# A change to a kernel

A Trainium2 kernel in raw Bass. Each change is traced through the code before it is run; then its result is given, and at the end why.

## The inputs

From the reference program:

~~~python
kernel_name = 'mk_gnn_preln_d2_gnn_r32_90ce99'
~~~

The reference program's inputs, by name, type and shape:

~~~text
x: float32 [3125, 128]
src: int32 [53125]
dst: int32 [53125]
edge_attr_64: float32 [53125, 64]
edge_weight: float32 [53125]
L0_gnn_W_lin: float32 [128, 128]
L0_gnn_b_lin: float32 [128]
L0_gnn_W_edge: float32 [64, 128]
L0_gnn_b_edge: float32 [128]
L1_gnn_W1: float32 [128, 128]
L1_gnn_b1: float32 [128]
L1_gnn_W2: float32 [128, 128]
L1_gnn_b2: float32 [128]
~~~

## The kernel

This version passes the check below. Parts that the changes do not touch are left out, as marked.

~~~python
from contextlib import ExitStack
import concourse.bass as bass
from concourse import mybir
F32 = mybir.dt.float32
BF16 = mybir.dt.bfloat16
I32 = mybir.dt.int32
ALU = mybir.AluOpType
ACT = mybir.ActivationFunctionType
P = 128
BANK = 512
def build_graph_layers(nc, x, src, dst, edge_attr, edge_weight, W_lin, b_lin, W_edge, b_edge,
                       W1, b1, W2, b2, out):
    N, D = x.shape
    E, DE = edge_attr.shape
    T = -(-N // P)
    NP = T * P
    NR = N - (T - 1) * P
    C = -(-E // P)
    ER = E - (C - 1) * P
    K = 4
    PL = C // K
    LROW = K * P
    LR = E - (PL - 1) * LROW
    DX = DE + 2
# ... lines 25 to 27 left out
    TC = T + 1
# ... lines 29 to 32 left out
    STG = 4
    NSTG = 4
    UNIT = STG * NSTG
    UNITS = C // UNIT
# ... lines 37 to 40 left out
    with ExitStack() as ctx:
        def sb(name, shape, dt=F32):
            return ctx.enter_context(nc.sbuf_tensor(name, shape, dt))
        def sem(name):
            return ctx.enter_context(nc.semaphore(name))
# ... lines 46 to 53 left out
        arena = sb("arena", [P, 4 * NP])
        rows = arena[:, :].rearrange("p (a m n) -> p a m n", a=2, m=2)
        wslot = arena[:, :].rearrange("p (k n) -> p k n", k=4)
        iota_n = arena[:, 0:NP]
        onehot = arena[:, NP:3 * NP].rearrange("p (k n) -> p k n", k=2)
# ... lines 59 to 64 stand in the diff
        metaP = sb("metaP", [P, 3, C])
        edge_acc = sb("edge_acc", [P, T, DX])
        last_row = sb("last_row", [P, NR])
        ohd = sb("ohd", [P, 4, P])
        ohs = sb("ohs", [P, 4, P])
# ... lines 70 to 72 left out
        iotaF = sb("iotaF", [P, P])
        iotaD = sb("iotaD", [P, P])
        pcol = sb("pcol", [P, 1])
        ident = sb("ident", [P, P])
        identB = sb("identB", [P, P], BF16)
        triB = sb("triB", [P, P], BF16)
        pick = sb("pick", [P, 2 * T - 1], BF16)
        spread = sb("spread", [T, T, P], BF16)
        zeros = sb("zeros", [P, BANK])
        ones_col = sb("ones_col", [P, 1])
        listI = sb("listI", [P, 2, LROW + 1], I32)
        listF = sb("listF", [P, 3, LROW])
        scratch = sb("scratch", [P, 9 * C])
        ti = scratch[:, 0:3 * C].bitcast(I32).rearrange("p (k c) -> p k c", k=3)
        tf = scratch[:, 3 * C:9 * C].rearrange("p (k c) -> p k c", k=6)
        parts = [scratch[:, q * (NP // 2):(q + 1) * (NP // 2)].bitcast(BF16) for q in range(2)]
        parts.append(sumT[:, 0:NP // 2].bitcast(BF16))
        shiB = sb("shiB", [P, C], BF16)
        dhiB = sb("dhiB", [P, C], BF16)
        cumB = sb("cumB", [T, C], BF16)
        before = sb("before", [P, C])
# ... lines 94 to 99 stand in the diff
        bufF = sb("bufF", [1, T])
        bufI = sb("bufI", [1, T], I32)
        unitF = sb("unitF", [1, T])
        unitI = sb("unitI", [1, T + 1], I32)
        flagI = sb("flagI", [1, 1], I32)
        slotF = sb("slotF", [P, 2, 3])
        slotI = sb("slotI", [P, 2, 1], I32)
# ... lines 107 to 126 left out
        acc = psum("acc", [P, 8 * BANK])
# ... lines 128 to 136 left out
        pos_ready = sem("pos_ready")
        meta_kept = sem("meta_kept")
        lists_taken = sem("lists_taken")
        edge_w_t = sem("edge_w_t")
        first_part = sem("first_part")
        rest_ready = sem("rest_ready")
        second_part = sem("second_part")
        ln_shift = sem("ln_shift")
# ... lines 145 to 151 stand in the diff
        hi_ready = sem("hi_ready")
        oh_src_ready = sem("oh_src_ready")
        oh_dst_ready = sem("oh_dst_ready")
        tot_done = sem("tot_done")
        cum_ready = sem("cum_ready")
        rank_done = sem("rank_done")
        rank_taken = sem("rank_taken")
# ... lines 159 to 178 left out
        stage_in = [sem(f"stage_in{k}") for k in range(NSTG)]
        scattered = [sem(f"scattered{k}") for k in range(NSTG)]
# ... lines 181 to 189 left out
        parts_ready = sem("parts_ready")
# ... lines 191 to 206 left out
        deg_safe = sem("deg_safe")
        deg_sqrt = sem("deg_sqrt")
        out_done = sem("out_done")
        dve_chain = sem("dve_chain")
        fast_chain = sem("fast_chain")
# ... lines 212 to 218 stand in the diff
        STORES = 4
        EDGE_ADDS = (4, 8, 12, 16, 20)
        FROM = 3
        ADD = 1
        PIECES = 6 * 2 * 3
        def pieces_at(j):
            twos = PIECES - (TC - FROM)
            first = max(0, j - FROM) + min(max(0, j - FROM), twos)
            return list(range(first, first + (1 if j - FROM >= twos else 2))) if j >= FROM else []
# ... lines 228 to 255 left out
        def _(sp):
            full = (PL - 1) * LROW
            def load_rows(to, a, done):
# ... lines 259 to 261 left out
                sp.dma_start(to[PL - 1:PL, 0:LR], a[full:E].rearrange("(p n) -> p n", p=1)).then_inc(done, 16)
# ... lines 263 to 278 left out
            sp.dma_start(b1s[:, :], b1.rearrange("(a d) -> a d", a=1).broadcast_to([P, D])).then_inc(weights_in, 16)
            sp.dma_start(b2s[:, :], b2.rearrange("(a d) -> a d", a=1).broadcast_to([P, D])).then_inc(weights_in, 16)
            def stage_edges(unit, k):
                row = unit * (UNIT * P) + k * (STG * P)
                sp.dma_start(stage[:, k, :, 0:DE],
                             edge_attr[bass.ds(row, STG * P), :].rearrange("(c p) f -> p c f", p=P)).then_inc(stage_in[k], 16)
            def stage_meta(unit, k):
                sp.dma_start(stage[:, k, :, DE:ROW],
                             metaX[:, bass.ds(unit * UNIT + k * STG, STG), :]).then_inc(stage_in[k], 16)
            for k in range(NSTG):
                stage_edges(0, k)
            sp.wait_ge(pos_ready, 1)
            for k in range(NSTG):
                stage_meta(0, k)
            for n in range(FIRST):
                for k in range(NSTG):
# ... lines 295 to 300 stand in the diff
                    if last:
                        at = (C - STG) * P
                        sp.dma_start(stage[:, k, 0:STG - 1, 0:DE],
                                     edge_attr[at:(C - 1) * P, :].rearrange("(c p) f -> p c f", p=P)).then_inc(stage_in[k], 16)
                        sp.dma_start(stage[0:ER, k, STG - 1, 0:DE], edge_attr[(C - 1) * P:E, :]).then_inc(stage_in[k], 16)
# ... lines 306 to 308 left out
                def refill(n, ks):
                    for k in ks:
                        sp.wait_ge(scattered[k], n * (16 * STG) + 16 * STG)
                        stage_load(n + 1, k)
                def next_units(first, end):
                    with sp.If(first < end):
                        with sp.Fori(first, end) as n:
                            refill(n, range(NSTG))
                def unit(t):
# ... lines 318 to 324 stand in the diff
                def tile_records(t, par):
                    first, end = unit(t), unit(t + 1)
                    with sp.If(first < end):
                        next_units(first, end - 1)
                        held = sp.value_load(heldI[0:1, bass.ds(t, 1)], min_val=1, max_val=NSTG)
                        for k in range(NSTG):
# ... lines 331 to 339 left out
                ends = [sp.value_load(tailI[0:1, q:q + 1], min_val=1, max_val=2 * NSTG) for q in range(2)]
                for n in range(2 * NSTG):
                    k = n % NSTG
                    sp.wait_ge(scattered[k], (UNITS - 1 + n // NSTG) * 16 * STG)
                    if n < NSTG:
                        stage_load(UNITS - 1, k, last=(k == NSTG - 1))
                    for q, end in enumerate(ends):
# ... lines 347 to 350 left out
                sp.wait_ge(sum_done, 1)
                for r in range(2):
                    def load_weights(q, c):
                        k = slot_of(r, c)
                        sp.wait_ge(w_used, q * 4 + (c + 1 + r * T))
# ... lines 356 to 362 stand in the diff
                with sp.Fori(0, HALF - 1) as i:
                    for k in range(2):
                        sp.wait_ge(chunk_done, 2 * i + k + 1)
                        sp.dma_start(erow[:, k, 0:DE], edge_attr[bass.ds(i * (2 * P) + k * P, P), :]).then_inc(erow_in[k], 16)
                sp.wait_ge(chunk_done, C - 1)
# ... lines 368 to 376 left out
            for g in range(NB):
                sp.wait_ge(rows_done, 2 * NB + g + 1)
                lo, hi = group(g)[0], group(g)[-1] + 1
                if hi == T:
                    sp.dma_start(out[(T - 1) * P:N, :], z_sb[0:NR, T - 1, :]).then_inc(out_done, 16)
                else:
                    sp.dma_start(out[lo * P:hi * P, :].rearrange("(t p) f -> p t f", p=P), z_sb[:, lo:hi, :]).then_inc(out_done, 16)
            sp.wait_ge(out_done, 16 * NB)
        @block.gpsimd
        def _(pool):
            tail = LEAD // 32 * 32
            pool.memset(listI[tail:P, 0, LR:LROW + 1], -1).then_inc(list_pads, 1)
            pool.memset(listI[tail:P, 1, LR:LROW + 1], N - 1).then_inc(list_pads, 1)
            pool.memset(listF[tail:P, 2, LR:LROW], 0.0).then_inc(list_pads, 1)
            pool.wait_ge(list_pads, 3)
            pool.iota(iotaF[:, :], [[1, P]], base=0, channel_multiplier=0,
                      allow_small_or_imprecise_dtypes=True).then_inc(pool_consts, 1)
            pool.iota(pcol[:, :], [[0, 1]], base=0, channel_multiplier=1,
                      allow_small_or_imprecise_dtypes=True).then_inc(pool_consts, 1)
            pool.memset(rec[:, 1, :, :], 0.0).then_inc(rec_zero, 1)
# ... lines 397 to 418 stand in the diff
                        for c in range(STG):
                            scatter(k, c)
                for k in range(NSTG):
                    pool.wait_ge(stage_in[k], UNITS * 32 + (16 if k == NSTG - 1 else 0))
                    for c in range(STG):
                        scatter(k, c, ER if k == NSTG - 1 and c == STG - 1 else P)
            with pool.Else():
# ... lines 426 to 428 left out
                for r in range(3):
                    pool.wait_ge(table_out, 16 * (r + 1))
                    with pool.Fori(0, HALF) as i:
                        for k in range(2):
                            pool.wait_ge(idx_ready, 2 * i + k + 1 + r * C)
                            pool.wait_ge(msg_ready, 2 * i + k + 1 + r * C)
                            pool.sem_inc(pool_turn, 1)
                            pool.indirect_dma_start(
                                out=gath[:, k, :], out_offset=None, in_=table[:, :],
# ... lines 438 to 454 stand in the diff
            act.wait_ge(ln_var, 1)
            act.activation(std[:, :], std[:, :], ACT.Sqrt).then_inc(ln_std, 1)
            act.wait_ge(ln_shift, 1)
            for t in range(T):
                ins = act.activation(z_sb[:, t, :], x_sb[:, t, :], ACT.Relu, bias=shift[:, t:t + 1], scale=rstd[:, t:t + 1])
            ins.then_inc(z_ready, 1)
            def copy_sums(r, dstT, n):
                for b, (lo, hi) in enumerate(banks):
                    act.wait_ge(sum_done, r * NB + b + 1)
                    act.activation(dstT[0:n, lo:hi], acc[0:n, lo:hi], ACT.Copy).then_inc(sum_copied, 1)
            fast = sorted_fits(act)
            with act.If(fast):
                def weigh(tt, u):
# ... lines 468 to 470 left out
                    act.wait_ge(ohd_ready, tt * (2 * TC) + u + 1)
                    act.activation(ohw[:, s, :], ohs[:, s, :], ACT.Copy,
                                   scale=rec[:, (u // TC) % 2, j, DE + 1:DE + 2]).then_inc(ohw_ready, 1)
                AHEAD = 2
                def take_last(t):
                    act.wait_ge(last_added, t)
                    act.activation(last_row[:, :], work[0][:, 3 * P:3 * P + NR], ACT.Copy).then_inc(last_taken, 1)
                def store_row(tt, par, q):
                    if q == 0:
                        act.wait_ge(row_ready, tt * 2 + (par + 1))
                    cols = slice(q * N // STORES, (q + 1) * N // STORES)
                    act.dma_start(wmat[bass.ds(tt * (2 * P) + par * P, P), cols], rows[:, par, 1, cols]).then_inc(w_out[par], 16)
                def tile(tt, par):
# ... lines 484 to 486 left out
                    for j in range(TC):
# ... lines 488 to 498 left out
                        act.wait_ge(built, tt * (2 * TC) + (u + 5))
                        if j == 4 and not first:
                            take_last(tt * 2 + par)
                        if j == TC - 1:
                            act.activation(second[:, par, 0:2 * P], work[j % 2][:, 0:2 * P], ACT.Copy).then_inc(rec_free, 1)
                            act.activation(second[:, par, 2 * P:2 * P + DX], work[j % 2][:, 2 * P:2 * P + DX],
                                           ACT.Copy).then_inc(evac, 1)
# ... lines 506 to 509 left out
                        act.activation(edge_row[:, par, j, :], work[j % 2][:, 2 * P:2 * P + DX], ACT.Copy).then_inc(evac, 1)
                rows_z = z_sb[:, :, :].rearrange("p t f -> p (t f)")
                act.wait_ge(z_ready, 1)
                for q in range(PIECE):
                    at = slice(q * NP // PIECE, (q + 1) * NP // PIECE)
                    act.activation(parts[0][:, at], rows_z[:, at], ACT.Copy).then_inc(first_part, 1)
                for q in range(PIECE):
                    at = slice(q * NP // PIECE, (q + 1) * NP // PIECE)
                    act.wait_ge(rest_ready, q + 1)
                    act.activation(parts[1][:, at], rows_z[:, at], ACT.Copy).then_inc(second_part, 1)
                act.sem_inc(rec_free, 2)
# ... lines 521 to 528 left out
                for g, (lo, hi) in enumerate(banks):
                    if g < NB - 1:
                        act.activation(sumT[:, lo:hi], acc[:, lo:hi], ACT.Copy).then_inc(sum_copied, 1)
                    act.wait_ge(edge_t, g + 1)
                    act.activation(edgeT[0:DX, lo:hi], work[g % 2][0:DX, 0:hi - lo], ACT.Copy).then_inc(sum_copied, 1)
                    if g == 1:
                        act.wait_ge(w_out[0], 16 * STORES * (T // 2 + 1))
                        act.sem_inc(w_stored, 1)
                act.wait_ge(sum_copied, 2 * NB - 1)
                act.sem_inc(sum_copied, 1)
# ... lines 539 to 564 left out
        def _(pe):
            def turn_list(f):
                for k in range(K):
                    mm = pe.transpose(acc[:, (4 + f) * BANK + k * PL:(4 + f) * BANK + (k + 1) * PL],
                                      listF[0:PL, f, k * P:(k + 1) * P], ident[0:PL, 0:PL])
                return mm
            pe.wait_ge(ident_set, 1)
            pe.wait_ge(lists_f, 2)
            turn_list(0)
            turn_list(1).then_inc(lists_t, 1)
# ... lines 575 to 601 stand in the diff
            pe.wait_ge(pairs_copied, 1)
            for g in range(G):
                mm = pe.matmul(acc[0:T, 4 * BANK:4 * BANK + T], ident[0:G * T, g * T:(g + 1) * T],
                               cnt[0:G * T, g * T:(g + 1) * T], start=(g == 0), stop=(g == G - 1))
            mm.then_inc(count_done, 1)
            pe.wait_ge(rowsum_ready, 1)
            pe.matmul(acc[0:1, 6 * BANK:6 * BANK + T], rowsum[:, :], upto[:, :], start=True,
                      stop=True).then_inc(cum_done, 1)
            pe.wait_ge(bad_ready, 1)
            pe.matmul(acc[0:1, 6 * BANK + 64:6 * BANK + 65], bad[:, 2:3], ones_col[:, :], start=True, stop=True).then_inc(bad_done, 1)
            def clear_sums(n, bs):
                for lo, hi in bs:
                    pe.matmul(acc[0:n, lo:hi], zeros[:, 0:n], zeros[:, 0:hi - lo], start=True, stop=False,
                              skip_group_check=True)
            def chunk_sums(r):
                n = DX if r == 0 else P
                clear_sums(n, banks)
                with pe.Fori(0, HALF) as i:
                    for k in range(2):
# ... lines 621 to 628 left out
                        for lo, hi in banks:
                            mm = pe.matmul(acc[0:n, lo:hi], lhs, onehot[:, k, lo:hi], start=False, stop=False,
                                           skip_group_check=True)
                        mm.then_inc(chunk_done, 1)
                if r >= 2:
                    for t in range(T):
                        mm = pe.matmul(acc[:, t * P:(t + 1) * P], z_sb[:, t, :], ident[:, :], start=False,
                                       stop=False, skip_group_check=True)
                else:
                    mm = pe.matmul(acc[0:n, NP - P:NP], zeros[:, 0:n], zeros[:, 0:P], start=False, stop=False,
                                   skip_group_check=True)
                mm.then_inc(sum_done, 1)
                pe.wait_ge(sum_done, r * NB + 1)
                pe.sem_inc(sum_done, NB - 1)
            def project(r, g):
                for t in group(g):
                    cols = slice(t * P, (t + 1) * P)
                    mm = pe.matmul(acc[:, cols], sumT[:, cols], (wl, w1, w2)[r][:, :], start=True, stop=(r > 0))
                    if r == 0:
                        mm = pe.matmul(acc[:, cols], edgeT[0:DX, cols], we[0:DX, :], start=False, stop=True)
                mm.then_inc(proj_done, 1)
            fast = sorted_fits(pe)
            with pe.If(fast):
# ... lines 652 to 658 stand in the diff
                    lo = n // 3 * (BANK // 2)
                    hi = lo + BANK // 2
                    return pe.matmul(acc[:, lo:hi], parts[n % 3][:, bass.ds(t * P, P)], upper_half(rows[:, par, 0, lo:hi]),
                                     start=False, stop=False, skip_group_check=True)
                def sum_row_last(t, par):
                    for q in range(3):
                        mm = pe.matmul(work[0][:, 3 * P:3 * P + NR], parts[q][:, bass.ds(t * P, P)],
                                       upper_half(rows[:, par, 0, 6 * BANK:N]), start=(q == 0), stop=(q == 2),
                                       skip_group_check=True)
                    return mm
                def chunk(tt, par, j):
                    u = par * TC + j
                    s, b = u % 4, work[j % 2]
                    if j in WEIGHED:
                        pe.wait_ge(ohd_ready, tt * (2 * TC) + (u + 1))
                    else:
                        pe.wait_ge(ohw_ready, tt * (2 * BY_ACT) + (par * BY_ACT + j + 1 - sum(w < j for w in WEIGHED)))
# ... lines 676 to 681 stand in the diff
                            mm.then_inc(row_summed, 1)
                    if not isinstance(tt, int) or tt * 2 * TC + u >= 2:
                        pe.wait_ge(evac, tt * (2 * TC) + (u - 1))
                    if j == 4 and not (isinstance(tt, int) and tt == 0 and par == 0):
                        sum_row_last(tt * 2 + (par - 1), 1 - par)
                    n = nodes_of(j)
                    pe.matmul(b[:, 0:n], upper_half(ohd[:, s, :]), upper_half(ohs[:, s, 0:n]), start=True, stop=True,
                              skip_group_check=True)
                    for piece in pieces[1:]:
                        sum_row(tt * 2 + (par - 1), 1 - par, piece)
                    pe.matmul(b[:, P:P + n], ohd[:, s, :], ohw[:, s, 0:n], start=True, stop=(j < TC - 1),
                              skip_group_check=True)
                    if j == TC - 1:
                        pe.matmul(b[:, P:2 * P], identB[:, :], identB[:, :], start=False, stop=True, skip_group_check=True)
                    pe.matmul(b[:, 2 * P:2 * P + DX], ohs[:, s, :], rec[:, par, j, 0:DX], start=True, stop=True,
                              skip_group_check=True).then_inc(built, 1)
# ... lines 698 to 703 left out
                pe.wait_ge(evac, T * TC)
                sum_row_last(T - 1, 0).then_inc(row_summed, 1)
                pe.wait_ge(row_summed, T + 2)
                pe.sem_inc(sum_done, 2 * NB)
                pe.sem_inc(w_used, 4)
                pe.wait_ge(weights_in, 16 * 8)
                pe.wait_ge(bias_sum, 1)
                def turn_edges(g):
                    if g >= 2:
                        pe.wait_ge(sum_copied, 2 * g - 2)
                    for t in group(g):
                        mm = pe.transpose(work[g % 2][0:DX, (t % 4) * P:(t % 4 + 1) * P], edge_acc[:, t, :], ident[:, :])
                    mm.then_inc(edge_t, 1)
# ... lines 717 to 724 left out
            with pe.Else():
# ... lines 726 to 729 left out
                for t in range(T):
                    mm = pe.matmul(acc[:, 7 * BANK + t:7 * BANK + t + 1], edgeT[0:DX, t * P:(t + 1) * P], sel[0:DX, :],
                                   start=True, stop=True)
                mm.then_inc(deg_done, 1)
# ... lines 734 to 737 left out
            for r in range(1, 3):
                with pe.If(fast):
                    def weigh_tile(q, c):
# ... lines 741 to 744 left out
                        for b, (lo, hi) in enumerate(banks):
                            hi = min(hi, N)
# ... lines 747 to 749 left out
                            mm = pe.matmul(acc[:, lo:hi], hslot[:, k, :], wslot[:, k, lo:hi], start=first,
                                           stop=False, skip_group_check=True)
                            if isinstance(q, int) and t == T - 1:
                                mm.then_inc(sum_done, 1)
                        if not (isinstance(q, int) and t == T - 1):
                            mm.then_inc(w_used, 1)
                        else:
                            pe.wait_ge(sum_done, (r + 2) * NB)
                            pe.sem_inc(w_used, 1)
# ... lines 759 to 767 left out
        def _(dve):
            def chained(done):
                count = [0]
                def link(ins):
                    count[0] += 1
                    ins.then_inc(done, 1)
                    dve.wait_ge(done, count[0])
                return link
            link, link_fast, link_general = chained(dve_chain), chained(fast_chain), chained(general_chain)
            def wide(col):
                return col.unsqueeze(2).broadcast_to([P, T, D])
            def variances():
                dve.tensor_scalar(std[:, :], mv[:, :, 1], EPS, None, ALU.add).then_inc(ln_var, 1)
            dve.wait_ge(pool_consts, 2)
            dve.tensor_scalar(ident[:, :], iotaF[:, :], pcol[:, :], None, ALU.is_equal).then_inc(ident_set, 1)
            dve.tensor_scalar(identB[:, :], iotaF[:, :], pcol[:, :], None, ALU.is_equal)
            dve.tensor_scalar(triB[:, :], iotaF[:, :], pcol[:, :], None, ALU.is_gt)
            dve.tensor_scalar(pick[:, :], iotaF[:, 0:2 * T - 1], float(T - 1), None, ALU.is_equal)
# ... lines 786 to 866 stand in the diff
            for t in range(T):
                last = dve.bn_stats(stats[:, t, :], x_sb[:, t, :])
            link(last)
            for t in range(T):
                last = dve.bn_aggr(mv[:, t, :], stats[:, t, :])
            link(last)
# ... lines 873 to 875 left out
            dve.scalar_tensor_tensor(out=shift[:, :], in0=mv[:, :, 0], scalar=-1.0, in1=rstd[:, :],
                                     op0=ALU.mult, op1=ALU.mult).then_inc(ln_shift, 1)
            dve.wait_ge(pairs_done, 1)
            dve.tensor_copy(cnt[0:G * T, :], acc[0:G * T, 5 * BANK:5 * BANK + G * T]).then_inc(pairs_copied, 1)
            dve.wait_ge(count_done, 1)
            dve.tensor_reduce(rowsum[:, :], acc[0:T, 4 * BANK:4 * BANK + T], mybir.AxisListType.X, ALU.add).then_inc(rowsum_ready, 1)
            link(dve.scalar_tensor_tensor(out=cnt[0:T, 0:T], in0=ident[0:T, 0:T], scalar=-float(P),
                                          in1=acc[0:T, 4 * BANK:4 * BANK + T], op0=ALU.mult, op1=ALU.add))
            link(dve.tensor_reduce(bad[0:T, 1:2], cnt[0:T, 0:T], mybir.AxisListType.X, ALU.max))
            link(dve.tensor_scalar(bad[0:T, 1:2], bad[0:T, 1:2], -float(P), 0.0, ALU.add, ALU.max))
            link(dve.tensor_tensor(bad[:, 2:3], bad[:, 0:1], bad[:, 1:2], ALU.add))
# ... lines 887 to 893 stand in the diff
            dve.tensor_scalar(unitI[:, 1:T + 1], unitI[:, 1:T + 1], (UNIT * P).bit_length() - 1, None, ALU.arith_shift_right)
            link(dve.tensor_scalar(bufI[:, :], bufI[:, :], (STG * P).bit_length() - 1, None, ALU.arith_shift_right))
            dve.tensor_scalar(tailI[:, :], bufI[:, T - 3:T - 1], -(UNITS - 2) * NSTG, 1, ALU.add, ALU.max)
            link(dve.scalar_tensor_tensor(out=heldI[:, :], in0=unitI[:, 1:T + 1], scalar=-float(NSTG), in1=bufI[:, :],
                                          op0=ALU.mult, op1=ALU.add))
            dve.tensor_scalar(heldI[:, :], heldI[:, :], NSTG, 1, ALU.add, ALU.max)
            link(dve.tensor_scalar(unitF[:, 0:1], unitI[:, T - 3:T - 2], float(UNITS - 2), None, ALU.is_gt))
            link(dve.tensor_tensor(bad[0:1, 2:3], bad[0:1, 2:3], unitF[:, 0:1], ALU.add))
            dve.tensor_tensor(bad[:, 2:3], bad[:, 2:3], bad[:, 3:4], ALU.add).then_inc(bad_ready, 1)
            dve.wait_ge(bad_done, 1)
            dve.tensor_scalar(flagI[:, :], acc[0:1, 6 * BANK + 64:6 * BANK + 65], 0.0, None, ALU.is_equal).then_inc(flag_ready, 1)
            dve.wait_ge(weights_in, 16 * 8)
            dve.tensor_tensor(we[DE:DE + 1, :], we[DE:DE + 1, :], be[DE:DE + 1, :], ALU.add).then_inc(bias_sum, 1)
            def take_slots(n, i, k):
                dve.tensor_copy(slotF[:, k, :], metaP[:, :, bass.ds(2 * i + k, 1)].rearrange("p f a -> p (f a)")).then_inc(ew_ready, 1)
            def one_hot(k):
                dve.tensor_scalar(onehot[:, k, :], iota_n, slotF[:, k, 0:1], None, ALU.is_equal).then_inc(oh_ready, 1)
            def weigh_rows(r):
                with dve.Fori(0, HALF) as i:
                    for k in range(2):
# ... lines 914 to 916 left out
                        dve.tensor_copy(slotI[:, k, :], metaP[:, 1, bass.ds(2 * i + k, 1)]).then_inc(idx_ready, 1)
                        dve.wait_ge(ew_ready, n + (r + 1) * C)
                        one_hot(k)
                        dve.wait_ge(gath_in[k], i * 16 + 16 + r * HALF * 16)
                        dve.tensor_scalar(msg[:, k, :], gath[:, k, :], ones_col[:, :] if r == 0 else slotF[:, k, 2:3],
# ... lines 922 to 927 stand in the diff
                for q in range(PIECE):
                    at = slice(q * NP // PIECE, (q + 1) * NP // PIECE)
                    dve.wait_ge(first_part, q + 1)
                    dve.tensor_tensor(rowsF[:, at], rowsF[:, at], parts[0][:, at], ALU.subtract).then_inc(rest_ready, 1)
                for q in range(PIECE):
                    at = slice(q * NP // PIECE, (q + 1) * NP // PIECE)
                    dve.wait_ge(second_part, q + 1)
                    last = dve.tensor_tensor(parts[2][:, at], rowsF[:, at], parts[1][:, at], ALU.subtract)
                last.then_inc(parts_ready, 1)
                dve.sem_inc(edge_added, 2)
                dve.sem_inc(last_added, 1)
                def one_hots(tt, u):
                    par, j, s = (u // TC) % 2, u % TC, u % 4
                    r = rec[:, par, j, :]
                    if j == 0:
                        dve.wait_ge(rec_in[par], tt * 16 + (16 + 16 * (u // (2 * TC))))
                    dve.wait_ge(built, tt * (2 * TC) + (u + 1))
# ... lines 945 to 964 left out
                def add_second(t, par):
                    dve.wait_ge(evac, t * TC + TC)
                    at = rows[:, par, :, bass.ds(t * P, P)]
                    dve.tensor_tensor(at, at, second[:, par, 0:2 * P].rearrange("p (m n) -> p m n", m=2),
                                      ALU.add).then_inc(row_ready, 1)
                    at = edge_acc[:, bass.ds(t, 1), :].rearrange("p a f -> p (a f)")
                    dve.wait_ge(edge_added, t + 2)
                    dve.tensor_tensor(at, at, second[:, par, 2 * P:2 * P + DX], ALU.add).then_inc(second_added, 1)
# ... lines 973 to 1008 left out
            def proj(g):
                lo, hi = banks[g]
# ... lines 1011 to 1013 left out
            for g in range(NB + 1):
# ... lines 1015 to 1018 left out
                if g:
                    dve.wait_ge(rows_done, g)
                    for t in group(g - 1):
                        last = dve.bn_stats(stats[:, t, :], x_sb[:, t, :])
# ... lines 1023 to 1028 left out
            for t in group(NB - 1):
                last = dve.bn_aggr(mv[:, t, :], stats[:, t, :])
# ... lines 1031 to 1046 left out
            def scale_back(r, g):
                dve.wait_ge(proj_done, r * NB + g + 1)
                for t in group(g):
                    last = dve.scalar_tensor_tensor(out=z_sb[:, t, :], in0=acc[:, t * P:(t + 1) * P], scalar=dinv[:, t:t + 1],
# ... lines 1051 to 1079 left out
~~~

## The check

Each version is built for the chip and then run in the instruction-level simulator with its race detector on. The run must end, and the outputs must be finite and agree with the reference within bounds. A version can fail by a data race, a semaphore race, a deadlock, NaN or inf, wrong values, a read of memory that it has not written, or a refusal by the build. The simulator fills memory that was never written with NaN and refuses most reads of bytes that still belong to an earlier tile.

## Change 1, to the kernel above

~~~diff
--- before.py
+++ after.py
@@ -59,6 +59,7 @@
         arena_b = arena[:, :].bitcast(BF16)
         oh_src = arena_b[:, 0:T * C].rearrange("p (j c) -> p j c", j=T)
         oh_dst = arena_b[:, T * C:2 * T * C]
+        dst_by_chunk = oh_dst.rearrange("p (c t) -> p c t", t=T)
         rec = sb("rec", [P, 2, TC, REC])
         stage = sb("stage", [P, NSTG, STG, ROW])
         metaX = sb("metaX", [P, C, MX])
@@ -94,6 +95,9 @@
         bad = sb("bad", [P, 4])
         cnt = sb("cnt", [P, 5 * T])
         rowsum = sb("rowsum", [T, 1])
+        carry = sb("carry", [T, 1])
+        far = sb("far", [P, 1])
+        iotaB = sb("iotaB", [P, T], BF16)
         upto = sb("upto", [T, T])
         heldI = sb("heldI", [1, T], I32)
         tailI = sb("tailI", [1, 2], I32)
@@ -145,7 +149,9 @@
         ident_set = sem("ident_set")
         pool_consts = sem("pool_consts")
         consts = sem("consts")
-        zeros_out = sem("zeros_out")
+        spread_set = sem("spread_set")
+        zeros_first = sem("zeros_first")
+        zeros_rest = sem("zeros_rest")
         bias_sum = sem("bias_sum")
         lists_f = sem("lists_f")
         lists_t = sem("lists_t")
@@ -212,7 +218,13 @@
         general_chain = sem("general_chain")
         pool_turn = sem("pool_turn")
         HALF = C // 2
-        FIRST = 1
+        FIRST = 3
+        EARLY = (FIRST + 1) * UNIT
+        PARTS = ((0, EARLY), (EARLY, C))
+        ZFIRST = 8
+        G = 5
+        PAIRS = [(c, min(C, c + 20 * G)) for c in range(0, C - 20, 20 * G)]
+        PAIRS[-1] = (PAIRS[-1][0], C)
         PIECE = 5
         WEIGHED = range(2, TC, 3)
         BY_ACT = TC - len(WEIGHED)
@@ -295,6 +307,7 @@
                     sp.wait_ge(scattered[k], (n + 1) * 16 * STG)
                     stage_edges(n + 1, k)
                     stage_meta(n + 1, k)
+            sp.wait_ge(pos_ready, 2)
             fast = sorted_fits(sp)
             with sp.If(fast):
                 def stage_load(unit, k, last=False):
@@ -318,7 +331,8 @@
                     return sp.value_load(unitI[0:1, bass.ds(t, 1)], min_val=0, max_val=UNITS - 2)
                 def load_records(t, par):
                     if par:
-                        sp.wait_ge(zeros_out, 16 * T)
+                        sp.wait_ge(zeros_first, 16 * ZFIRST)
+                        sp.wait_ge(zeros_rest, 16 * (T - ZFIRST))
                     sp.wait_ge(rec_free, t + 1)
                     at = records[bass.ds(t * (P * TC), P * TC), :].rearrange("(p j) r -> p j r", p=P)
                     sp.dma_start(rec[:, par, :, :], at).then_inc(rec_in[par], 16)
@@ -356,7 +370,8 @@
                         sp.dma_start(wslot[:, k, 0:N], wmat[bass.ds(q * (4 * P) + c * P, P), :]).then_inc(w_in[k], 16)
                     weight_tiles(sp, load_weights)
             with sp.Else():
-                sp.wait_ge(zeros_out, 16 * T)
+                sp.wait_ge(zeros_first, 16 * ZFIRST)
+                sp.wait_ge(zeros_rest, 16 * (T - ZFIRST))
                 for k in range(NSTG):
                     sp.wait_ge(stage_in[k], 32 * (FIRST + 1))
                 sp.wait_ge(gen_consts, 2)
@@ -397,22 +412,22 @@
             pool.memset(x_sb[:, T - 1, :], 0.0).then_inc(pads_set, 1)
             pool.memset(we[:, :], 0.0).then_inc(pads_set, 1)
             pool.memset(ones_col[:, :], 1.0).then_inc(pool_consts, 1)
-            pool.memset(zeros[:, :], 0.0).then_inc(pool_consts, 1)
             pool.memset(metaX[:, :, 0], 1.0).then_inc(pool_consts, 1)
-            pool.memset(edge_acc[:, :, :], 0.0).then_inc(pool_consts, 1)
             def scatter(k, c, n=P):
                 pool.indirect_dma_start(
                     out=records[:, :], out_offset=bass.IndirectOffsetOnAxis(
                         ap=stage[0:n, k, c, REC:ROW].bitcast(I32), axis=0),
                     in_=stage[0:n, k, c, 0:REC], in_offset=None).then_inc(scattered[k], 16)
-            pool.wait_ge(zeros_out, 16 * T)
-            for k in range(NSTG):
-                pool.wait_ge(stage_in[k], 32)
-                for c in range(STG):
-                    scatter(k, c)
+            pool.wait_ge(zeros_first, 16 * ZFIRST)
+            for n in range(FIRST):
+                for k in range(NSTG):
+                    pool.wait_ge(stage_in[k], n * 32 + 32)
+                    for c in range(STG):
+                        scatter(k, c)
             fast = sorted_fits(pool)
             with pool.If(fast):
-                with pool.Fori(1, UNITS - 1) as n:
+                pool.wait_ge(zeros_rest, 16 * (T - ZFIRST))
+                with pool.Fori(FIRST, UNITS - 1) as n:
                     for k in range(NSTG):
                         pool.wait_ge(stage_in[k], n * 32 + 32)
                         pool.sem_inc(pool_turn, 1)
@@ -438,17 +453,19 @@
                                 in_offset=bass.IndirectOffsetOnAxis(ap=slotI[:, k, :], axis=0)).then_inc(gath_in[k], 16)
         @block.scalar
         def _(act):
+            act.wait_ge(ident_set, 1)
+            act.activation(spread[:, :, :], ident[0:T, 0:T].unsqueeze(2).broadcast_to([T, T, P]), ACT.Copy).then_inc(spread_set, 1)
             act.wait_ge(rec_zero, 1)
             for t in range(T):
                 act.dma_start(records[t * P * TC:(t + 1) * P * TC, :].rearrange("(p j) r -> p j r", p=P),
-                              rec[:, 1, :, :]).then_inc(zeros_out, 16)
+                              rec[:, 1, :, :]).then_inc(zeros_first if t < ZFIRST else zeros_rest, 16)
             def keep_list(f):
                 act.activation(metaP[:, f, :].rearrange("p (l k) -> p l k", k=K),
                                acc[:, (4 + f) * BANK:(4 + f) * BANK + K * PL].rearrange("p (k l) -> p l k", k=K), ACT.Copy)
-            act.wait_ge(lists_taken, 1)
+            act.wait_ge(lists_taken, 3)
             for f in range(2):
                 keep_list(f)
-            act.wait_ge(lists_taken, 2)
+            act.wait_ge(lists_taken, 4)
             act.activation(metaP[:, 2, :].rearrange("p (l k) -> p l k", k=K),
                            acc[:, 6 * BANK:6 * BANK + K * PL].rearrange("p (k l) -> p l k", k=K),
                            ACT.Copy).then_inc(meta_kept, 1)
@@ -575,27 +592,28 @@
             pe.wait_ge(edge_w_in, 16 * 3)
             turn_list(2).then_inc(edge_w_t, 1)
             pe.wait_ge(consts, 1)
-            pe.wait_ge(pool_consts, 6)
-            tot = acc[0:T, 7 * BANK:7 * BANK + C]
-            for j in range(T):
-                pe.wait_ge(oh_src_ready, j + 1)
-                mm = pe.matmul(tot, pick[:, T - 1 - j:2 * T - 1 - j], oh_src[:, j, :], start=(j == 0), stop=(j == T - 1))
-            mm.then_inc(tot_done, 1)
-            pe.wait_ge(cum_ready, 1)
-            for j in range(T):
-                if j >= 4:
-                    pe.wait_ge(rank_taken, j - 3)
-                o = acc[:, (j % 4) * BANK:(j % 4) * BANK + C]
-                pe.matmul(o, triB[:, :], oh_src[:, j, :], start=True, stop=False)
-                pe.matmul(o, spread[:, j, :], cumB[:, :], start=False, stop=True).then_inc(rank_done, 1)
-            G = 5
+            pe.wait_ge(spread_set, 1)
+            for q, (lo, hi) in enumerate(PARTS):
+                tot = acc[0:T, 7 * BANK + lo:7 * BANK + hi]
+                for j in range(T):
+                    pe.wait_ge(oh_src_ready, q * T + j + 1)
+                    mm = pe.matmul(tot, pick[:, T - 1 - j:2 * T - 1 - j], oh_src[:, j, lo:hi], start=(j == 0), stop=(j == T - 1))
+                mm.then_inc(tot_done, 1)
+                pe.wait_ge(cum_ready, q + 1)
+                for j in range(T):
+                    if q * T + j >= 4:
+                        pe.wait_ge(rank_taken, q * T + j - 3)
+                    o = acc[:, (j % 4) * BANK:(j % 4) * BANK + hi - lo]
+                    pe.matmul(o, triB[:, :], oh_src[:, j, lo:hi], start=True, stop=False)
+                    pe.matmul(o, spread[:, j, :], cumB[:, lo:hi], start=False, stop=True).then_inc(rank_done, 1)
             pairs = acc[0:G * T, 5 * BANK:5 * BANK + G * T].rearrange("p (c j) -> p c j", c=G)
             src_by_chunk = oh_src.rearrange("p j c -> p c j")
-            pe.wait_ge(oh_dst_ready, 1)
             pe.wait_ge(meta_kept, 1)
-            for q in range(C // G):
-                pe.matmul(pairs, oh_dst[:, q * G * T:(q + 1) * G * T], src_by_chunk[:, q * G:(q + 1) * G, :],
-                          start=(q == 0), stop=False, skip_group_check=True)
+            for n, (lo, hi) in enumerate(PAIRS):
+                pe.wait_ge(oh_dst_ready, n + 1)
+                for c in range(lo, hi - G + 1, G):
+                    pe.matmul(pairs, oh_dst[:, c * T:(c + G) * T], src_by_chunk[:, c:c + G, :],
+                              start=(c == 0), stop=False, skip_group_check=True)
             mm = pe.matmul(pairs[0:T, 0, :], oh_dst[:, (C - 1) * T:C * T], src_by_chunk[:, C - 1, :],
                            start=False, stop=True, skip_group_check=True)
             mm.then_inc(pairs_done, 1)
@@ -652,7 +670,6 @@
                 pe.sem_inc(built, 4)
                 pe.sem_inc(row_summed, 2)
                 clear_sums(P, banks[:6])
-                pe.wait_ge(parts_ready, 1)
                 def sum_row(t, par, n):
                     if n == 0:
                         pe.wait_ge(row_ready, t + 1)
@@ -676,6 +693,8 @@
                     pieces = []
                     if not (isinstance(tt, int) and tt == 0 and par == 0):
                         pieces = pieces_at(j)
+                    if isinstance(tt, int) and tt == 0 and par == 1 and j == FROM:
+                        pe.wait_ge(parts_ready, 1)
                     for n in pieces[:1]:
                         mm = sum_row(tt * 2 + (par - 1), 1 - par, n)
                         if n == PIECES - 1:
@@ -786,81 +805,89 @@
             dve.tensor_scalar(upto[:, :], iotaF[0:T, 0:T], pcol[0:T, :], None, ALU.is_ge)
             dve.tensor_scalar(sel[:, :], pcol[:, :], float(DE + 1), None, ALU.is_equal)
             dve.tensor_scalar(iotaD[:, :], iotaF[:, :], 1.0, None, ALU.add)
+            dve.tensor_copy(iotaB[:, :], iotaF[:, 0:T])
+            dve.memset(zeros[:, :], 0.0)
+            dve.memset(carry[:, :], 0.0).then_inc(consts, 1)
             dve.wait_ge(lists_in, 16 * 6)
             for f in range(2):
                 dve.tensor_copy(listF[0:PL, f, :], listI[0:PL, f, 0:LROW]).then_inc(lists_f, 1)
-            dve.tensor_scalar(spread[:, :, :], iotaF[0:T, 0:T].unsqueeze(2).broadcast_to([T, T, P]), pcol[0:T, :], None,
-                              ALU.is_equal).then_inc(consts, 1)
-            dve.wait_ge(lists_t, 1)
             S_HI, D_HI, WR, POS, S_LO, D_LO = range(6)
-            for f in range(2):
-                last = dve.tensor_copy(ti[:, f, :].rearrange("p (l k) -> p l k", k=K),
-                                       acc[:, (4 + f) * BANK:(4 + f) * BANK + K * PL].rearrange("p (k l) -> p l k", k=K))
-            link(last)
-            dve.sem_inc(lists_taken, 1)
-            dve.tensor_scalar(ti[:, 2, :], ti[:, 0, :], 7, None, ALU.arith_shift_right)
-            link(dve.tensor_scalar(listI[:, 0, 0:C], ti[:, 1, :], 7, None, ALU.arith_shift_right))
-            dve.tensor_copy(shiB[:, :], ti[:, 2, :])
-            dve.tensor_copy(dhiB[:, :], listI[:, 0, 0:C])
-            dve.tensor_copy(tf[:, S_HI, :], ti[:, 2, :]).then_inc(hi_ready, 1)
-            dve.tensor_copy(tf[:, D_HI, :], listI[:, 0, 0:C]).then_inc(hi_ready, 1)
-            dve.wait_ge(hi_ready, 2)
-            for j in range(T):
-                dve.tensor_scalar(oh_src[:, j, :], shiB[:, :], float(j), None, ALU.is_equal).then_inc(oh_src_ready, 1)
-            dve.wait_ge(pool_consts, 6)
-            dve.tensor_scalar(ti[:, 0, :], ti[:, 0, :], P - 1, None, ALU.bitwise_and)
-            dve.tensor_scalar(ti[:, 1, :], ti[:, 1, :], P - 1, None, ALU.bitwise_and)
-            dve.tensor_tensor(tf[:, D_LO, :], tf[:, S_HI, :], tf[:, D_HI, :], ALU.is_equal)
-            dve.tensor_scalar(tf[:, WR, :], tf[:, S_HI, :], -1.0 / P, T / P, ALU.mult, ALU.add)
-            link(dve.scalar_tensor_tensor(out=tf[:, S_HI, :], in0=tf[:, D_HI, :], scalar=float(P * TC), in1=tf[:, S_HI, :],
-                                          op0=ALU.mult, op1=ALU.add))
-            dve.tensor_tensor(tf[:, D_LO, :], tf[:, D_LO, :], tf[:, WR, :], ALU.mult)
-            dve.tensor_scalar(metaX[:, :, 3], ti[:, 1, :], 1.0, None, ALU.add)
-            dve.tensor_copy(metaX[:, :, 2], ti[:, 0, :])
-            dve.wait_ge(edge_w_t, 1)
-            link(dve.tensor_copy(metaX[:, :, 1].rearrange("p (l k) -> p l k", k=K),
-                                 acc[:, 6 * BANK:6 * BANK + K * PL].rearrange("p (k l) -> p l k", k=K)))
-            dve.sem_inc(lists_taken, 1)
-            earlier = [before[:, :], tf[:, S_LO, :]]
-            for e in earlier:
-                last = dve.memset(e, 0.0)
-            link(last)
-            tot = acc[0:T, 7 * BANK:7 * BANK + C]
-            dve.wait_ge(tot_done, 1)
-            link(dve.tensor_copy(tf[0:T, POS, :], tot))
-            link(dve.tensor_tensor_scan(tf[0:T, WR, :], ones_col[0:T, :].broadcast_to([T, C]),
-                                        tf[0:T, POS, :], 0.0, ALU.mult, ALU.add))
-            link(dve.tensor_tensor(tf[0:T, WR, :], tf[0:T, WR, :], tf[0:T, POS, :], ALU.subtract))
-            link(dve.tensor_copy(ti[0:T, 2, :], tf[0:T, WR, :]))
-            link(dve.tensor_scalar(ti[0:T, 2, :], ti[0:T, 2, :], 255, None, ALU.bitwise_and))
-            dve.tensor_copy(cumB[:, :], ti[0:T, 2, :]).then_inc(cum_ready, 1)
-            for j in range(T):
-                dve.wait_ge(rank_done, j + 1)
-                if j >= 2:
-                    dve.wait_ge(rank_taken, j - 1)
-                last = dve.copy_predicated(earlier[j % 2], oh_src[:, j, :].bitcast(mybir.dt.uint16),
-                                           acc[:, (j % 4) * BANK:(j % 4) * BANK + C])
-                last.then_inc(rank_taken, 1)
-            dve.wait_ge(rank_taken, T)
-            link(dve.tensor_tensor(before[:, :], before[:, :], tf[:, S_LO, :], ALU.add))
-            link(dve.tensor_copy(ti[:, 2, :], before[:, :]))
-            dve.tensor_scalar(listI[:, 0, 0:C], ti[:, 2, :], P - 1, None, ALU.bitwise_and)
-            link(dve.tensor_scalar(listI[:, 1, 0:C], ti[:, 2, :], P, None, ALU.bitwise_and))
-            dve.tensor_copy(tf[:, WR, :], listI[:, 0, 0:C])
-            link(dve.tensor_copy(tf[:, POS, :], listI[:, 1, 0:C]))
-            link(dve.scalar_tensor_tensor(out=tf[:, S_HI, :], in0=tf[:, WR, :], scalar=float(TC), in1=tf[:, S_HI, :],
-                                          op0=ALU.mult, op1=ALU.add))
-            link(dve.tensor_tensor(tf[:, POS, :], tf[:, POS, :], tf[:, D_LO, :], ALU.mult))
-            link(dve.tensor_tensor(tf[:, POS, :], tf[:, POS, :], tf[:, S_HI, :], ALU.add))
-            dve.tensor_copy(metaX[:, :, 4].bitcast(I32), tf[:, POS, :]).then_inc(pos_ready, 1)
-            dst_by_chunk = oh_dst.rearrange("p (c t) -> p c t", t=T)
-            for j in range(T):
-                last = dve.tensor_scalar(dst_by_chunk[:, :, j], dhiB[:, :], float(j), None, ALU.is_equal)
-            last.then_inc(oh_dst_ready, 1)
-            G = 5
+            earlier = [before, tf[:, S_LO, :]]
+            def listed(f, lo, hi):
+                return acc[:, (4 + f) * BANK:(4 + f) * BANK + K * PL].rearrange("p (k l) -> p l k", k=K)[:, lo // K:hi // K, :]
+            def by_list(a):
+                return a.rearrange("p (l k) -> p l k", k=K)
+            def record_rows(q, lo, hi):
+                at = slice(lo, hi)
+                tot = acc[0:T, 7 * BANK + lo:7 * BANK + hi]
+                if q == 0:
+                    dve.wait_ge(lists_t, 1)
+                link(dve.tensor_copy(by_list(ti[:, 0, at]), listed(0, lo, hi)))
+                link(dve.tensor_scalar(ti[:, 2, at], ti[:, 0, at], 7, None, ALU.arith_shift_right))
+                link(dve.tensor_copy(shiB[:, at], ti[:, 2, at]))
+                for j in range(T):
+                    dve.tensor_scalar(oh_src[:, j, at], shiB[:, at], float(j), None, ALU.is_equal).then_inc(oh_src_ready, 1)
+                dve.tensor_copy(tf[:, S_HI, at], ti[:, 2, at])
+                link(dve.tensor_copy(by_list(ti[:, 1, at]), listed(1, lo, hi)))
+                dve.sem_inc(lists_taken, 1)
+                dve.tensor_scalar(ti[:, 0, at], ti[:, 0, at], P - 1, None, ALU.bitwise_and)
+                link(dve.tensor_scalar(listI[:, 0, at], ti[:, 1, at], 7, None, ALU.arith_shift_right))
+                dve.tensor_scalar(ti[:, 1, at], ti[:, 1, at], P - 1, None, ALU.bitwise_and)
+                dve.tensor_copy(dhiB[:, at], listI[:, 0, at])
+                last = dve.tensor_copy(tf[:, D_HI, at], listI[:, 0, at])
+                for e in earlier:
+                    dve.memset(e[:, at], 0.0)
+                dve.wait_ge(tot_done, q + 1)
+                link(dve.tensor_copy(tf[0:T, POS, at], tot))
+                link(dve.tensor_tensor_scan(tf[0:T, WR, at], ones_col[0:T, :].broadcast_to([T, hi - lo]),
+                                            tf[0:T, POS, at], 0.0, ALU.mult, ALU.add))
+                link(dve.scalar_tensor_tensor(out=tf[0:T, POS, at], in0=tf[0:T, WR, at], scalar=carry[:, :],
+                                              in1=tf[0:T, POS, at], op0=ALU.add, op1=ALU.subtract))
+                link(dve.tensor_copy(ti[0:T, 2, at], tf[0:T, POS, at]))
+                link(dve.tensor_scalar(ti[0:T, 2, at], ti[0:T, 2, at], 255, None, ALU.bitwise_and))
+                dve.tensor_copy(cumB[:, at], ti[0:T, 2, at]).then_inc(cum_ready, 1)
+                link(dve.tensor_scalar(carry[:, :], tf[0:T, WR, hi - 1:hi], carry[:, :], None, ALU.add))
+                dve.tensor_tensor(tf[:, D_LO, at], tf[:, S_HI, at], tf[:, D_HI, at], ALU.is_equal)
+                dve.tensor_scalar(tf[:, WR, at], tf[:, S_HI, at], -1.0 / P, T / P, ALU.mult, ALU.add)
+                link(dve.scalar_tensor_tensor(out=tf[:, S_HI, at], in0=tf[:, D_HI, at], scalar=float(P * TC),
+                                              in1=tf[:, S_HI, at], op0=ALU.mult, op1=ALU.add))
+                link(dve.tensor_tensor(tf[:, D_LO, at], tf[:, D_LO, at], tf[:, WR, at], ALU.mult))
+                dve.tensor_scalar(metaX[:, at, 3], ti[:, 1, at], 1.0, None, ALU.add)
+                dve.tensor_copy(metaX[:, at, 2], ti[:, 0, at])
+                dve.wait_ge(edge_w_t, 1)
+                link(dve.tensor_copy(by_list(metaX[:, at, 1]), listed(2, lo, hi)))
+                dve.sem_inc(lists_taken, 1)
+                for j in range(T):
+                    dve.wait_ge(rank_done, q * T + j + 1)
+                    if j >= 2:
+                        dve.wait_ge(rank_taken, q * T + j - 1)
+                    dve.copy_predicated(earlier[j % 2][:, at], oh_src[:, j, at].bitcast(mybir.dt.uint16),
+                                        acc[:, (j % 4) * BANK:(j % 4) * BANK + hi - lo]).then_inc(rank_taken, 1)
+                dve.wait_ge(rank_taken, (q + 1) * T)
+                link(dve.tensor_tensor(before[:, at], before[:, at], tf[:, S_LO, at], ALU.add))
+                link(dve.tensor_copy(ti[:, 2, at], before[:, at]))
+                dve.tensor_scalar(listI[:, 0, at], ti[:, 2, at], P - 1, None, ALU.bitwise_and)
+                link(dve.tensor_scalar(listI[:, 1, at], ti[:, 2, at], P, None, ALU.bitwise_and))
+                dve.tensor_copy(tf[:, WR, at], listI[:, 0, at])
+                link(dve.tensor_copy(tf[:, POS, at], listI[:, 1, at]))
+                link(dve.scalar_tensor_tensor(out=tf[:, S_HI, at], in0=tf[:, WR, at], scalar=float(TC),
+                                              in1=tf[:, S_HI, at], op0=ALU.mult, op1=ALU.add))
+                link(dve.tensor_tensor(tf[:, POS, at], tf[:, POS, at], tf[:, D_LO, at], ALU.mult))
+                link(dve.tensor_tensor(tf[:, POS, at], tf[:, POS, at], tf[:, S_HI, at], ALU.add))
+                if q == 0:
+                    dve.wait_ge(pool_consts, 4)
+                dve.tensor_copy(metaX[:, at, 4].bitcast(I32), tf[:, POS, at]).then_inc(pos_ready, 1)
+            for q, (lo, hi) in enumerate(PARTS):
+                record_rows(q, lo, hi)
+            for lo, hi in PAIRS:
+                dve.tensor_tensor(dst_by_chunk[:, lo:hi, :], dhiB[:, lo:hi].unsqueeze(2).broadcast_to([P, hi - lo, T]),
+                                  iotaB[:, :].unsqueeze(1).broadcast_to([P, hi - lo, T]), ALU.is_equal).then_inc(oh_dst_ready, 1)
             link(dve.memset(bad[:, :], 0.0))
             link(dve.tensor_tensor(listF[0:PL, 0, 0:LROW - 1], listF[0:PL, 1, 0:LROW - 1], listF[0:PL, 1, 1:LROW], ALU.is_gt))
             link(dve.tensor_reduce(bad[0:PL, 0:1], listF[0:PL, 0, 0:LROW - 1], mybir.AxisListType.X, ALU.add))
+            link(dve.tensor_reduce(far[:, :], dhiB[:, 0:FIRST * UNIT], mybir.AxisListType.X, ALU.max))
+            link(dve.scalar_tensor_tensor(out=bad[:, 0:1], in0=far[:, :], scalar=float(ZFIRST), in1=bad[:, 0:1],
+                                          op0=ALU.is_ge, op1=ALU.add))
             dve.wait_ge(next_in, 16)
             link(dve.tensor_tensor(bad[0:PL - 1, 3:4], listF[0:PL - 1, 1, LROW - 1:LROW], listI[0:PL - 1, 1, LROW:LROW + 1], ALU.is_gt))
             dve.wait_ge(x_in, 32)
@@ -887,7 +914,7 @@
             dve.wait_ge(cum_done, 1)
             ends = acc[0:1, 6 * BANK:6 * BANK + T]
             link(dve.memset(unitI[:, :], FIRST))
-            dve.tensor_scalar(unitF[:, :], ends, float(UNIT * P - 1), float((FIRST + 2) * UNIT * P - 1), ALU.add, ALU.max)
+            dve.tensor_scalar(unitF[:, :], ends, float(UNIT * P - 1), float((FIRST + 1) * UNIT * P - 1), ALU.add, ALU.max)
             link(dve.tensor_scalar(bufF[:, :], ends, float(STG * P - 1), None, ALU.add))
             dve.tensor_copy(unitI[:, 1:T + 1], unitF[:, :])
             link(dve.tensor_copy(bufI[:, :], bufF[:, :]))
@@ -922,6 +949,7 @@
                                           None, ALU.mult).then_inc(msg_ready, 1)
             fast = sorted_fits(dve)
             with dve.If(fast):
+                dve.memset(edge_acc[:, :, :], 0.0)
                 dve.memset(sumT[:, 6 * BANK:NP], 0.0)
                 dve.memset(wslot[:, :, N:NP], 0.0)
                 rowsF = z_sb[:, :, :].rearrange("p t f -> p (t f)")
~~~

### Trace

1. Hunks in order.
- `dst_by_chunk` becomes a shared view of `oh_dst`.
- New SBUF: `carry`, `far`, `iotaB`.
- `zeros_out` becomes `zeros_first` and `zeros_rest`; `spread_set` is new.
- `FIRST` 1→3, `EARLY` = 64, `PARTS`, `ZFIRST` = 8, `PAIRS`.
- SP: a wait for `pos_ready` 2, and split zero waits.
- Pool: drops the memsets of `zeros` and `edge_acc`; the early scatters cover three units.
- ACT: builds `spread`, splits the zero DMAs, waits `lists_taken` 3 and 4.
- PE: drops `wait_ge(pool_consts, 6)`; totals and ranks run twice; pairs run in groups; `parts_ready` moves.
- DVE: `record_rows` runs per part, the pool wait changes, `far` feeds `bad`, the clip uses `FIRST + 1`, and `edge_acc` is zeroed in the fast branch.

2. Sizes. `rows[..., 6 * BANK:N]` has NR columns, so T = 25 and NP = 3200. `oh_dst` in the arena needs 50C ≤ 25600, so C ≤ 512. `parts` in `scratch` needs 9C ≥ 3200. The old pair loop plus the C-1 matmul needs C mod 5 = 1. Taking C as a multiple of 16, which the printed lines do not state, C would be 416 or 496.

3. `PAIRS` for C = 416: starts 0, 100, 200, 300, the last extended to (300, 416). The PE loop there runs c = 300..410, covering chunks to 414, and 415 goes to the extra matmul. For C = 496 the last group (400, 496) ends at c = 490, covering 494, then 495. DVE increments `oh_dst_ready` once per group and PE waits n+1. Coverage is exact.

4. Rank banks across parts. In part 1, j = 0 uses bank 0 and waits `rank_taken` ≥ 22, while part 0's j = 24 also used bank 0. Could it be overwritten early? PE first waits `cum_ready` 2, which DVE gives only after `dve.wait_ge(rank_taken, (q + 1) * T)` = 25 in part 0. For part 1, j = 4, the wait is 26, which is j = 0's read. The banks are protected.

5. Totals. Part 1 writes bank 7 from column 64 with `start=True`, which clears bits and not data. Part 0's total was read and linked before `cum_ready` 1, which PE awaited. DVE computes WR + carry - POS, the exclusive sum; carry then adds the part's last inclusive value. The arithmetic holds.

6. List banks 4 to 6. `lists_taken` goes 1, 2 in part 0 and 3, 4 in part 1. At 3 DVE has finished banks 4 and 5, so ACT may read them while DVE reads bank 6; at 4 ACT may take bank 6. PE writes pairs in bank 5 only after `meta_kept`. No two engines share a bank here.

7. Staging. SP loads units 1, 2, 3 after `scattered[k]` ≥ 64, 128, 192, so units 0..2 have landed. Their metadata covers columns to 63, all of part 0 (`pos_ready` 1). Pool scatters n = 0..2 with waits 32, 64, 96, then `Fori(FIRST, UNITS - 1)` begins at 3. The clip gives 8191 >> 11 = 3 = `unitI[0]`. A tile with end 3 skips its loop, but all its edges lie in units 0..2, already waited for. The general path's 32 * 4 agrees with four staged units.

8. Zero fills. Early scatters wait for the first eight tiles' zeros only. `far` rejects the fast path if an early destination tile is ≥ 8. With sorted destinations, 6144 early edges touch the first few tiles. The rows are disjoint from `zeros_rest` for such data. Whether the detector takes an indirect write as all of `records` is not shown.

9. Removed pool waits, and what they covered. `zeros` is now a DVE memset ahead of the `consts` increment, which PE awaits. `spread` has `spread_set`. `edge_acc` is zeroed on DVE before its adders. PE's later read of `ones_col` follows `bad_ready`, which follows `wait_ge(pool_consts, 4)`. That leaves DVE's own reads.

10. Pool's increments of `pool_consts` are `iotaF` 1, `pcol` 2, `ones_col` 3, `metaX[:, :, 0]` 4. DVE waits 2 at its top. In `record_rows(0, ...)` it then executes `dve.tensor_tensor_scan(tf[0:T, WR, at], ones_col[0:T, :].broadcast_to(...), ...)`. Only later, before the column 4 write, comes `if q == 0: dve.wait_ge(pool_consts, 4)`. The old code waited 6 ahead of its scan. So the scan reads `ones_col` with no direct wait for the Pool memset that writes it.

11. Does another chain order them? Before the scan DVE waits `lists_in`, `lists_t` and `tot_done`. PE reaches `tot_done` through `ident_set`, `lists_f`, `edge_w_in`, `consts`, `spread_set` and `oh_src_ready`. `spread_set` needs only `ident_set` and is issued before ACT waits `rec_zero`. Any list load gated on `list_pads` precedes the `ones_col` memset in Pool order, and so do `rec_zero` and `pads_set`. The only printed increments at or after that memset are `pool_consts` 3 and 4, then the scatters, which themselves depend on `pos_ready`. SP's lines 263 to 278 are left out and could hold a wait; no printed line shows one. The engines synchronise only through semaphores, as the Trainium skill's architecture overview states, so the write and read are unordered. Elapsed time would usually let the memset finish first, but nothing enforces it.

12. The early `metaX` writes touch columns 1 to 3, while Pool's pending memset touches column 0; the words are disjoint. Column 0 is complete before `pos_ready`, because the wait for 4 precedes that increment.

13. `parts_ready` moves to tile 1, j = 3. `pieces_at(j)` is empty below `FROM`, and tile 0 has no pieces, so the first printed use of `parts` follows the wait. The last-piece sum at j = 4 comes later. `clear_sums` on banks 0 to 5 follows the flag, after DVE's rank and count reads.

14. Weighing: the arithmetic, banks and staging counts hold. The unprotected read of `ones_col` in the first scan is the first fault met. It is present on every schedule as a missing order, although the values would probably be right. The forecast is a data race report between Pool's memset and DVE's scan, with some doubt for the unseen SP lines.

Verdict before the run: it fails with a data race (chance of passing: 27 in 100).

### Result

The version failed with a data race.

~~~text
RaceCondition: Single-core race (core 0)
READ(ones_col) without proper synchronization with prior op WRITE(ones_col) which is Pool instruction #14, but this READ is only synchronized with Pool instructions through #10.
Prior Instruction I-1109 :  PL Memset out=[dt.float32@ones_col_set:[[1, 128], [1, 1]]] mode=Const constant=1065353216  update:S[pool_consts]++1
Current Instruction I-4890 : DVE TensorScalarPtr wait:S[dve_chain]>=6 out=[dt.float32@scratch_set+2080:[[3744, 25], [1, 64]]] in=[dt.float32@ones_col_set:[[1, 25], [0, 64]], 0, dt.float32@scratch_set+2496:[[3744, 25], [1, 64]]] op0=AluOpType.mult reverse0=False op1=AluOpType.add reverse1=False apply_transpose=False is_tensor_scalar_addr=False is_scalar_tensor_tensor=True is_tensor_tensor_scan=True negate_second_output=False  update:S[dve_chain]++1
~~~

## Trying a fix

Steps 10 and 11 found this: the scan reads `ones_col` (I-4890) while DVE is ordered only through Pool #10, and the memset is Pool #14 (I-1109). The wait for `pool_consts` 4 must precede the scan; moved there, it still guards `metaX` column 0.

~~~diff
--- before.py
+++ after.py
@@ -839,4 +839,6 @@
                     dve.memset(e[:, at], 0.0)
                 dve.wait_ge(tot_done, q + 1)
+                if q == 0:
+                    dve.wait_ge(pool_consts, 4)
                 link(dve.tensor_copy(tf[0:T, POS, at], tot))
                 link(dve.tensor_tensor_scan(tf[0:T, WR, at], ones_col[0:T, :].broadcast_to([T, hi - lo]),
@@ -875,6 +877,4 @@
                 link(dve.tensor_tensor(tf[:, POS, at], tf[:, POS, at], tf[:, D_LO, at], ALU.mult))
                 link(dve.tensor_tensor(tf[:, POS, at], tf[:, POS, at], tf[:, S_HI, at], ALU.add))
-                if q == 0:
-                    dve.wait_ge(pool_consts, 4)
                 dve.tensor_copy(metaX[:, at, 4].bitcast(I32), tf[:, POS, at]).then_inc(pos_ready, 1)
             for q, (lo, hi) in enumerate(PARTS):
~~~

Count 3 is the increment of the `ones_col` memset and 4 is the last, so the scan and every later DVE read follow it. Pool reaches both memsets, in the printed lines, without waiting on DVE, so no cycle appears. The remaining risk is a second fault that the first hid: early scatters beside the `zeros_rest` DMAs, or a left-out line. Concurrent scatters already passed in the old kernel, so passing is likely. Chance of passing: 80 in 100.

The patched version passed the check.

The run confirms that the race is gone and that no second fault shows in the simulator; the patched version was not run on a chip. The patch cures the fault and keeps the whole change. It orders slightly more than the scan needs: the scan needs count 3 alone, so the wait for 4 need not have moved, and waiting there for 4 also holds the scan for the `metaX[:, :, 0]` memset. By the order of Pool's increments, a wait for 3 before the scan, with 4 left in place, should serve too; that was not run.

## Why change 1 failed

The deciding rule comes from the message and from the Trainium skill's architecture overview: engines run independently and synchronize only through semaphores. Before the change, `dve.wait_ge(pool_consts, 6)` stood ahead of the scan on DVE and covered every Pool constant. Change 1 leaves only the wait for 2 ahead of the scan and puts the wait for 4 behind it, so a chip is exposed to a scan reading stale `ones_col`. Whether the timing would actually produce that is not run.

The trace in hindsight. The forecast was right, by the right cause: steps 10 and 11 decided it, and their conclusion holds. Step 11's list of Pool's later increments is incomplete: `pool_turn` and `gath_in` are printed too. They come after the early scatters, so they give the scan no order.

The message's partition step 3744 = 9 × 416 settles step 2's doubt: C is 416, one of its two candidates. The reported race also settles step 11's doubt over the unseen SP lines: they supply no order that covers the memset. Step 8 left open whether early scatters and `zeros_rest` would be reported as overlapping; the patched version keeps that arrangement and passes, so this check does not object, which settles nothing about a chip. Step 11's remark that the memset would usually finish first is a guess, not run. The trace named no second fault, and the run of the patched version showed none.

To carry over. When a wait on a shared setup semaphore is lowered, removed or moved later, list every buffer the old wait covered, constant operands such as `ones_col` included, and check that each access that relied on it is still ordered after the buffer's write, by the new wait or by another chain of waits.
